# A change to a kernel

A Trainium2 kernel in raw Bass. Each change is traced through the code before it is run; then its result is given, and at the end why.

## The inputs

From the reference program:

~~~python
kernel_name = 'mk_gps_d2_gnn_r8_1495c2'
~~~

The reference program's inputs, by name, type and shape:

~~~text
x: float32 [6250, 256]
src: int32 [200000]
dst: int32 [200000]
edge_type_8: int32 [200000]
node_type_4: int32 [6250]
L0_gnn_k_linears: float32 [4, 256, 256]
L0_gnn_q_linears: float32 [4, 256, 256]
L0_gnn_v_linears: float32 [4, 256, 256]
L0_gnn_a_linears: float32 [4, 256, 256]
L0_gnn_relation_att: float32 [8, 4, 64, 64]
L0_gnn_relation_msg: float32 [8, 4, 64, 64]
L0_gnn_relation_pri: float32 [8, 4]
L0_gnn_skip: float32 [4]
L0_mix_Wqkv: float32 [1536, 256]
L0_mix_Wout: float32 [256, 512]
L0_mix_bout: float32 [256]
L0_ffn_attention_mask: float32 [8, 1, 1, 512]
L0_ffn_wr: float32 [256, 1]
L0_ffn_br: float32 [1]
L0_ffn_w1: float32 [256, 1024]
L0_ffn_b1: float32 [1024]
L0_ffn_w2: float32 [1024, 256]
L0_ffn_b2: float32 [256]
L1_gnn_W1: float32 [256, 64]
L1_gnn_b1: float32 [64]
L1_gnn_g1: float32 [64]
L1_gnn_be1: float32 [64]
L1_gnn_W2: float32 [64, 2]
L1_gnn_b2: float32 [2]
L1_gnn_g2: float32 [2]
L1_gnn_be2: float32 [2]
L1_gnn_Wd: float32 [2, 256]
L1_gnn_bd: float32 [256]
L1_mix_w_norm1: float32 [256]
L1_mix_w_qkv: float32 [256, 768]
L1_mix_w_out: float32 [256, 256]
L1_mix_b_out: float32 [256]
L1_mix_w_norm2: float32 [256]
L1_ffn_Wr: float32 [256, 8]
L1_ffn_br: float32 [8]
L1_ffn_W1: float32 [8, 256, 256]
L1_ffn_b1: float32 [8, 256]
L1_ffn_g1: float32 [8, 256]
L1_ffn_be1: float32 [8, 256]
L1_ffn_m1: float32 [8, 256]
L1_ffn_v1: float32 [8, 256]
L1_ffn_W2: float32 [8, 256, 256]
L1_ffn_b2: float32 [8, 256]
L1_ffn_g2: float32 [8, 256]
L1_ffn_be2: float32 [8, 256]
L1_ffn_m2: float32 [8, 256]
L1_ffn_v2: float32 [8, 256]
L1_ffn_Wo: float32 [8, 256, 256]
L1_ffn_bo: float32 [8, 256]
~~~

## The kernel

This version passes the check below. Parts that the changes do not touch are left out, as marked.

~~~python
from contextlib import ExitStack
import numpy as np
import concourse.bass as bass
from concourse import mybir
F32 = mybir.dt.float32
I32 = mybir.dt.int32
U32 = mybir.dt.uint32
ALU = mybir.AluOpType
ACT = mybir.ActivationFunctionType
AX = mybir.AxisListType
P = 128
N = 6250
# ... lines 13 to 15 left out
NP = NT * P
NB = 50
BW = 126
RB = 13
T = RB * P
G = 8
GROUPS = 208
FULL = E // P
REST = E - FULL * P
NEG = -1.0e30
R, H, DK = 8, 4, 64
C_CNT, C_LAST, C_M, C_EX, C_V = 0, 1, 2, 6, 10
CW = C_V + D
class Chain:
    def __init__(self, eng, sem):
        self.eng, self.sem, self.n, self.base = eng, sem, 0, 0
# ... lines 32 to 41 left out
        self.outer, self.per = self.n, per
# ... lines 43 to 48 left out
def wait_after(eng, sems, i, s, back=0, per=1, less=0):
    j = s - back
    count = (i + j // len(sems) + 1) * per - less
    if not (isinstance(count, int) and count <= 0):
        eng.wait_ge(sems[j % len(sems)], count)
def wait_count(eng, sem, count):
    if not (isinstance(count, int) and count <= 0):
        eng.wait_ge(sem, count)
def in_turns(eng, groups, slots, parts, peeled=1):
    most = max(ahead for ahead, _ in parts)
    least = min(ahead for ahead, _ in parts)
    assert most <= slots and least >= -slots and groups % slots == 0
    def written_out(turns):
        for k in turns:
            for ahead, part in parts:
                if 0 <= k + ahead < groups:
                    part((k + ahead) // slots, (k + ahead) % slots)
    written_out(range(-most, peeled * slots))
    with eng.Fori(peeled, groups // slots - 1) as i:
        for s in range(slots):
            for ahead, part in parts:
                part(i + (s + ahead) // slots, (s + ahead) % slots)
    written_out(range(groups - slots, groups - least))
def index_tables(nc, sem, bank, c, dram, src, dst, etype):
    with ExitStack() as ctx:
        def sbt(name, shape, dt=F32):
            return ctx.enter_context(nc.sbuf_tensor(name, shape, dt))
        raw = sbt("raw_edges", [P, 4, RB, P], I32)
        prev_i = sbt("prev_i", [P, RB], I32)
# ... lines 78 to 86 left out
        wide, wide_i = sbt("block_steps", [P, NB]), sbt("block_steps_i", [P, NB], I32)
        first = sbt("first_step", [P, NB])
# ... lines 89 to 94 left out
        slot_i = sbt("carry_slot_i", [P, 1], I32)
        tile_f = sbt("tile_f", [P, RB])
        tile_i = sbt("tile_i", [P, RB], I32)
        blk = sbt("blk", [P, RB])
        blk_i = sbt("blk_i", [P, RB], I32)
# ... lines 100 to 106 left out
        cols = sbt("cols_s", [P, T // G, 3, G], F32)
        ends = sbt("ends_s", [P, T // G, 2, G], F32)
        loaded, filled, dve, tabled, counted, spread = (sem(x) for x in (
            "edges_loaded", "edges_filled", "index_chain", "tile_rows_written", "tiles_counted", "tile_counts_spread"))
        ready, gathered, turned, copied, stored = (sem(x) for x in (
# ... lines 112 to 116 left out
        def _(sp):
            sp.wait_ge(filled, 3)
            for n, (a, off) in enumerate(((dst, 0), (dst, 1), (src, 0), (etype, 0))):
                sp.dma_start(raw[:, n, 0:12, :], a[off:off + 12 * P * P].rearrange("(b p j) -> p b j", p=P, j=P)).then_inc(loaded, 16)
                rows = FULL - 12 * P
                sp.dma_start(raw[0:rows, n, 12, :],
                             a[off + 12 * P * P:off + FULL * P].rearrange("(p j) -> p j", j=P)).then_inc(loaded, 16)
                sp.dma_start(raw[rows:rows + 1, n, 12, 0:REST - off],
                             a[FULL * P + off:E].rearrange("(a j) -> a j", a=1)).then_inc(loaded, 16)
            last = dst[0:FULL * P].rearrange("(t j) -> t j", j=P)[:, P - 1:P]
            sp.dma_start(prev_i[1:P, 0:1], last[0:P - 1, :], allow_slow_non_contiguous=True).then_inc(loaded, 16)
            for b in range(1, RB):
                rows = min(P, FULL - (b * P - 1))
                sp.dma_start(prev_i[0:rows, b:b + 1], last[b * P - 1:b * P - 1 + rows, :],
                             allow_slow_non_contiguous=True).then_inc(loaded, 16)
# ... lines 132 to 140 left out
            sp.dma_start(dram["blocks"].rearrange("(b p) -> p b", p=P), blk_i[:], allow_slow_non_contiguous=True).then_inc(stored, 16)
            sp.wait_ge(copied, RB)
            sp.dma_start(dram["cols"].rearrange("p k c g -> p (k c g)"),
                         cols[:].rearrange("p k c g -> p (k c g)")).then_inc(stored, 16)
# ... lines 145 to 148 left out
        def _(v):
# ... lines 150 to 153 left out
            v.wait_ge(loaded, 16 * (12 + RB))
# ... lines 155 to 176 left out
            ch.link(v.tensor_scalar(last[:], bank[0][:, 0:NB], -1.0, float(T - 1), ALU.mult, ALU.add))
# ... lines 178 to 183 left out
            ch.link(v.tensor_tensor_scan(first[:], wide[:], c["zero"][:, 0:NB], 0.0, ALU.add, ALU.add))
            ch.link(v.tensor_tensor(first[:], first[:], wide[:], ALU.subtract))
            ch.done(v.memset(shift[:, 0:1], 0.0))
            ch.done(v.tensor_tensor(shift[:, 1:NB], last[:, 0:NB - 1], first[:, 1:NB], ALU.subtract))
# ... lines 188 to 190 left out
            ch.done(v.tensor_tensor(cmp[:], first[:, 1:NB].unsqueeze(1).broadcast_to([P, RB, NB - 1]),
# ... lines 192 to 204 left out
            ch.link(v.tensor_scalar(final[:], tile_f[:], -1.0, float(T - 1), ALU.mult, ALU.add))
# ... lines 206 to 214 left out
            v.wait_ge(gathered, 16 * RB)
# ... lines 216 to 229 left out
            for b in range(RB):
                v.wait_ge(turned, b + 1)
                k0, k1 = b * P // G, (b + 1) * P // G
                for x in range(5):
                    o = (ends if x % 2 else cols)[:, k0:k1, x // 2, :]
                    if x < 2:
                        o = o.bitcast(I32)
# ... lines 237 to 241 left out
        def _(g):
            g.wait_ge(ready, 1)
            g.wait_ge(tabled, 16)
            for b in range(RB):
                g.indirect_dma_start(out=st[:, b, :, :].rearrange("p c j -> p (c j)"), out_offset=None,
                                     in_=dram["tile_rows"],
                                     in_offset=bass.IndirectOffsetOnAxis(ap=tile_i[:, b:b + 1].bitcast(U32), axis=0)
                                     ).then_inc(gathered, 16)
        @block.tensor
        def _(t):
# ... lines 252 to 254 left out
            t.wait_ge(gathered, 16 * RB)
            t.wait_ge(inblock, 1)
            for b in range(RB):
# ... lines 258 to 261 left out
                ins.then_inc(turned, 1)
def constants(nc, sb, sem):
    ident = sb("ident", [P, P])
    iota_i = sb("iota_i", [P, P], I32)
    iota = sb("iota", [P, P])
    pcol_i = sb("pcol_i", [P, 1], I32)
    pcol = sb("pcol", [P, 1])
    tile_no_i = sb("tile_no_i", [P, RB], I32)
# ... lines 270 to 294 left out
def layernorm_turned(nc, sem, name, bank, c, x_dram, xt, xn_dram=None):
    with ExitStack() as ctx:
        def sbt(nm, shape, dt=F32):
            return ctx.enter_context(nc.sbuf_tensor(f"{name}_{nm}", shape, dt))
# ... lines 299 to 308 left out
        x_in, stats_made, var_ready, sd_ready, rs_ready, xn_ready, turned, taken, stored = (
            pair(n) for n in ("x_in", "stats", "var", "sd", "rs", "xn", "turned", "taken", "stored"))
# ... lines 311 to 313 left out
        rows = x_dram.rearrange("(g t p) d -> g p t d", p=P, t=LT)
        @block.sync
        def _(sp):
            with sp.Fori(0, groups // 2) as i:
                for s in range(2):
                    sp.wait_ge(xn_ready[s], i * LT)
                    sp.dma_start(x[:, s], rows[bass.ds(i * 2 + s, 1)].rearrange("g p t d -> (g p) t d")
                                 ).then_inc(x_in[s], 16)
        @block.gpsimd
        def _(g):
            if xn_dram is not None:
                out = xn_dram.rearrange("(g t p) d -> g p t d", p=P, t=LT)
                with g.Fori(0, groups // 2) as i:
# ... lines 327 to 333 left out
        def _(v):
# ... lines 335 to 343 left out
            def normalise(i, s):
# ... lines 345 to 347 left out
                wait_after(v, turned, i, s, 2)
# ... lines 349 to 353 left out
            def take(i, s):
                wait_after(v, turned, i, s)
# ... lines 356 to 363 left out
            in_turns(v, groups, 2, ((0, normalise), (1, statistics), (-1, take)))
        @block.scalar
        def _(a):
            a.wait_ge(eps_ready, 1)
            with a.Fori(0, groups // 2) as i:
# ... lines 369 to 373 left out
        def _(t):
            with t.Fori(0, groups // 2) as i:
                for s in range(2):
# ... lines 377 to 382 left out
                    ins.then_inc(turned[s], 1)
def edge_node_tables(nc, sem, bank, c, xt, w, dram):
    with ExitStack() as ctx:
        def sbt(nm, shape, dt=F32):
            return ctx.enter_context(nc.sbuf_tensor(f"tb_{nm}", shape, dt))
# ... lines 388 to 395 left out
        types = sbt("types", [P, 2, P], I32)
# ... lines 397 to 412 left out
        def _(sp):
# ... lines 414 to 427 left out
            with sp.Fori(0, NT // 2) as i:
# ... lines 429 to 433 left out
        def _(g):
            def store(i, s):
# ... lines 436 to 442 left out
            in_turns(g, NT, 2, ((0, store),))
# ... lines 444 to 447 left out
        def _(v):
# ... lines 449 to 452 left out
            for cc in range(2):
                for half in range(2):
                    b = cc * 2 + half
                    v.wait_ge(w_turned, b + 1)
                    rr = slice(half * 4, half * 4 + 4)
# ... lines 458 to 485 left out
            in_turns(v, NT, 2, ((1, take_kv), (2, masked_rows), (0, low)))
        @block.scalar
        def _(a):
            def take_q(i, s):
                wait_after(a, q_made, i, s)
                wait_after(a, q_stored, i, s, 2, per=16)
                a.activation(q[:, s, :], bank[0][:, 0:D], ACT.Copy).then_inc(q_taken[s], 1)
            def high(i, s):
                wait_after(a, stored, i, s, 2, per=16)
                for n in range(4):
                    wait_after(a, table_made, i, s, per=8, less=6 - 2 * n)
                    kind, cc = n // 2, n % 2
                    a.activation(tab[:, s, 4:8, kind * D + cc * P:kind * D + cc * P + P],
                                 bank[2 + (2 * n + 1) % 6][:].rearrange("p (r n) -> p r n", r=4), ACT.Copy
                                 ).then_inc(high_taken[s], 1)
            in_turns(a, NT, 2, ((1, take_q), (0, high)))
        @block.tensor
        def _(t):
# ... lines 504 to 526 left out
                wait_after(t, kv_taken, i, s)
                for m in range(8):
                    n, half = m // 2, m % 2
                    kind, cc = n // 2, n % 2
                    taken = (low_taken, high_taken)[half]
                    if m < 6:
                        wait_after(t, taken, i, s, 1, per=4)
                    else:
                        wait_after(t, taken, i, s, per=4, less=3)
                    t.matmul(bank[2 + m % 6][:], kv[:, s, kind, cc, :],
                             rt[:, cc, kind, half * 4:half * 4 + 4, :].rearrange("p r n -> p (r n)"),
                             start=True, stop=True).then_inc(table_made[s], 1)
            in_turns(t, NT, 2, ((1, project), (0, relate)))
SLOTS = 4
KC = D - C_V
PACK = G // 2
BITS = 6
def blocks_of(eng, packed, k):
    word = eng.value_load(packed[0:1, bass.ds(k, 1)], min_val=0, max_val=2 ** (PACK * BITS) - 1)
    return [((word >> (n * BITS)) & (2 ** BITS - 1)).with_bounds(min_val=0, max_val=NB - 1) for n in range(PACK)]
def pack_blocks(v, ch, blocks, packed_f, packed):
    four = blocks[:].rearrange("p (m n) -> p m n", n=PACK)
    ch.link(v.tensor_copy(packed_f[:], four[:, :, PACK - 1]))
    for n in range(PACK - 2, -1, -1):
# ... lines 551 to 556 stand in the diff
        def slots(nm):
            return [sem(f"ae_{nm}{s}") for s in range(SLOTS)]
# ... lines 559 to 565 stand in the diff
        ohs = sbt("edge_hot", [P, G, P])
        sc = sbt("scores", [P, SLOTS, G * H])
        fwd = sbt("fwd", [G * H, P])
# ... lines 569 to 610 stand in the diff
            sp.wait_ge(acc_stored, 32)
        @block.gpsimd
        def _(g):
            def gather(i, s, n):
                g.indirect_dma_start(out=kv[:, s, n, :], out_offset=None, in_=dram["table"],
                                     in_offset=bass.IndirectOffsetOnAxis(ap=index[:, s, n:n + 1].bitcast(U32), axis=0)
# ... lines 617 to 628 stand in the diff
                            wait_alone(g, gate)
                        gather(i, s, n)
        @block.vector
        def _(v):
            def turn(i, s, scores, rest, adds):
                iz, sz = i + (s + 1) // SLOTS, (s + 1) % SLOTS
                ia, sa = i + (s - 1) // SLOTS, (s - 1) % SLOTS
                if adds:
                    ka = ia * SLOTS + sa
                    at = blocks_of(v, packed, ka)
                def add(n):
                    if not adds:
                        return
                    v.wait_ge(sum_copied, ka * PACK + n + 1)
                    if n or not isinstance(ka, int) or ka:
                        v.wait_ge(sum_added, ka * PACK + n)
                    o = acc[:, bass.ds(at[n], 1), :].rearrange("p b n -> p (b n)")
                    v.tensor_tensor(o, o, step_sums[:, n, :], ALU.add).then_inc(sum_added, 1)
                if scores:
                    wait_after(v, gathered, iz, sz, per=16 * G)
                    wait_after(v, expanded, iz, sz)
                    k_ = kv[:, sz, :, 0:D]
                    v.tensor_tensor(k_, k_, psum[:, 0:4, :].rearrange("p b (t d) -> p (b t) d", d=D),
# ... lines 652 to 658 stand in the diff
                add(0)
                if rest:
                    wait_after(v, swept, i, s, per=2, less=1)
                    v.tensor_tensor_scan(mx[:, ::-1], mk[:, s, 1:P + 1][:, ::-1], fwd[:, ::-1], NEG, ALU.add, ALU.max
                                         ).then_inc(swept[s], 1)
                add(1)
                if rest:
                    wait_after(v, swept, i, s, per=2)
                    v.tensor_tensor(diff[:], st, mx[:], ALU.subtract).then_inc(maxed[s], 1)
                if scores:
                    wait_after(v, multiplied, iz, sz)
                    wait_after(v, turned, iz, sz, SLOTS)
                    v.tensor_reduce(sc[:, sz, :], kv[:, sz, :, 0:D].rearrange("p g (h d) -> p g h d", d=DK), AX.X, ALU.add
                                    ).then_inc(scored[sz], 1)
                add(2)
                if rest:
                    wait_after(v, back, i, s)
                    v.tensor_tensor(kv[:, s, :, KC + C_M:KC + C_EX],
                                    bank[6][:, P:P + G * H].rearrange("p (g h) -> p g h", h=H),
                                    col[:, s, 1, :].unsqueeze(2).broadcast_to([P, G, H]), ALU.mult).then_inc(weighted[s], 1)
                add(3)
                if rest:
                    wait_after(v, exps, i, s)
                    vv = kv[:, s, :, D:2 * D].rearrange("p g (h d) -> p g h d", h=H)
                    v.tensor_tensor(vv, vv, kv[:, s, :, KC + C_EX:KC + C_V].unsqueeze(3).broadcast_to([P, G, H, DK]),
                                    ALU.mult).then_inc(weighted[s], 1)
            ch = Chain(v, pack_chain)
            v.tensor_scalar(less_p[:], c["pcol"][:], -1.0, None, ALU.mult).then_inc(place_ready, 1)
# ... lines 687 to 693 stand in the diff
            with v.Fori(1, ITER - 1) as i:
                for s in range(SLOTS):
                    turn(i, s, True, True, True)
            for s in range(SLOTS):
                turn(ITER - 1, s, s + 1 < SLOTS, True, True)
            turn(ITER, 0, False, False, True)
        @block.scalar
        def _(a):
            def copy(i, s):
                k = i * SLOTS + s
                if not isinstance(k, int) or k:
                    a.wait_ge(sum_added, k * PACK)
                    a.wait_ge(carry_stored, k * 16)
                for n in range(PACK):
                    a.wait_ge(sum_made, k * PACK + n + 1)
                    a.activation(step_sums[:, n, :], bank[4 + n % 2][:, 0:CW], ACT.Copy).then_inc(sum_copied, 1)
            def exponents(i, s):
                wait_after(a, back, i, s)
                a.activation(kv[:, s, :, KC + C_EX:KC + C_V], bank[7][:, 0:G * H].rearrange("p (g h) -> p g h", h=H),
                             ACT.Exp).then_inc(exps[s], 1)
            def store(i, s):
                k = i * SLOTS + s
                a.wait_ge(sum_copied, k * PACK + PACK)
                a.dma_start(dram["carry"][bass.ds(k * G, G)].rearrange("(m x) n -> x m n", x=2), step_sums[BW:P, :, :]
# ... lines 718 to 735 stand in the diff
                wait_after(a, node_hot, i, s, per=2, less=1)
# ... lines 737 to 743 stand in the diff
            at = []
            def look_up(i, s):
                at[:] = [t.snap(x) for x in blocks_of(t, packed, i * SLOTS + s)]
            def expand(i, s):
                wait_after(t, node_hot, i, s, per=2)
                wait_after(t, multiplied, i, s, 1)
                for n in range(G):
                    ins = t.matmul(bank[n // 2][:, (n % 2) * D:(n % 2 + 1) * D], oht[:, s, n * P:(n + 1) * P],
                                   qb[:, bass.ds(at[n // 2], 1), :].rearrange("p b d -> p (b d)"), start=True, stop=True)
                ins.then_inc(expanded[s], 1)
            def turn(i, s):
                wait_after(t, scored, i, s)
                wait_after(t, maxed, i, s, 1)
                wait_after(t, weighted, i, s, 1, per=2, less=1)
                t.transpose(bank[6][0:G * H, 0:P], sc[:, s, :], c["ident"][:]).then_inc(turned[s], 1)
            def turn_back(i, s):
                wait_after(t, maxed, i, s)
                wait_after(t, exps, i, s, 1)
                wait_alone(t, t_gate)
                t.transpose(bank[7][:, 0:G * H], diff[:], c["ident"][0:G * H, 0:G * H])
                t.transpose(bank[6][:, P:P + G * H], mx[:], c["ident"][0:G * H, 0:G * H]).then_inc(back[s], 1)
            def total(i, s):
                k = i * SLOTS + s
                wait_after(t, marked, i, s, per=2)
                wait_after(t, edge_hot, i, s)
                wait_after(t, exps, i, s)
                wait_after(t, weighted, i, s, per=2)
                for n in range(G):
                    m = n // 2
                    if n % 2 == 0 and (not isinstance(k, int) or k * PACK + m > 1):
# ... lines 774 to 779 left out
            t.wait_ge(packed_ready, 1)
            in_turns(t, GROUPS, SLOTS, ((2, look_up), (0, turn), (-1, total), (0, turn_back), (2, expand)))
BIG = float(1 << 24)
TOP = NB * BW - 1
def merge_carried(nc, sem, psum, bank, c, dram, xt_kept, xt):
    with ExitStack() as ctx:
        def sbt(nm, shape, dt=F32):
            return ctx.enter_context(nc.sbuf_tensor(f"mc_{nm}", shape, dt))
# ... lines 788 to 791 left out
        gi, si = sbt("gi", [P, 1], I32), sbt("si", [P, 1], I32)
# ... lines 793 to 797 left out
        (rows_in, keys_in, zeroed, zstored, dve, indexed, node_in, merged, scattered, tri_made) = (
            sem(f"mc_{n}") for n in ("rows_in", "keys_in", "zeroed", "zstored", "dve", "indexed", "node_in", "merged",
# ... lines 800 to 805 left out
        assert T == GROUPS * G
        @block.sync
        def _(sp):
# ... lines 809 to 813 left out
            with sp.Fori(0, RB) as b:
                sp.wait_ge(merged, b)
                sp.dma_start(row[:], dram["carry"][bass.ds(b * P, P), :]).then_inc(rows_in, 16)
# ... lines 817 to 822 left out
        def _(g):
# ... lines 824 to 828 left out
            with g.Fori(0, RB) as b:
# ... lines 830 to 841 left out
        def _(v):
            ch = Chain(v, dve)
            v.wait_ge(tri_made, 2)
            with v.Fori(0, RB) as b:
# ... lines 846 to 858 left out
                v.wait_ge(rows_in, b * 16 + 16)
# ... lines 860 to 894 left out
        def _(a):
            with a.Fori(0, RB) as b:
# ... lines 897 to 901 left out
        def _(t):
            with t.Fori(0, RB) as b:
# ... lines 904 to 915 left out
def mix0_matrix(nc, sem, psum, bank, c, xt, wqkv, wout, wmix, xt_kept):
    INNER = MH * DK
    with ExitStack() as ctx:
        def sbt(nm, shape, dt=F32):
            return ctx.enter_context(nc.sbuf_tensor(f"m0_{nm}", shape, dt))
# ... lines 921 to 936 left out
        w_in, turned, taken, eps_ready, dve, xs_ready, projected, centred, squared, var_ready, sd_ready = sems(
            "w_in", "turned", "taken", "eps_ready", "dve", "xs_ready", "projected", "centred", "squared", "var_ready", "sd_ready")
# ... lines 939 to 950 left out
        def _(t):
            t.wait_ge(w_in, 32)
            for n in range(4):
# ... lines 954 to 956 left out
                ins.then_inc(turned, 1)
            for n in range(2):
# ... lines 959 to 961 left out
                ins.then_inc(turned, 1)
# ... lines 963 to 979 left out
            in_turns(t, NT, 2, ((2, project), (0, add)))
# ... lines 981 to 991 left out
        def _(a):
            a.wait_ge(eps_ready, 1)
            with a.Fori(0, NI) as i:
# ... lines 995 to 999 left out
        def _(g):
            def copy(i, s):
# ... lines 1002 to 1009 left out
            in_turns(g, NT, 2, ((2, copy), (1, square)))
        @block.vector
        def _(v):
            ch = Chain(v, dve)
            v.memset(eps[:], EPS_IN).then_inc(eps_ready, 1)
            for n in range(4):
                v.wait_ge(turned, n + 1)
                v.tensor_copy(wt[:, :, n * 2 * P:(n + 1) * 2 * P].rearrange("p c (f n) -> p f c n", f=2),
                              bank[n].rearrange("p (f c n) -> p f c n", f=2, c=2)).then_inc(taken, 1)
            for n in range(2):
                v.wait_ge(turned, 5 + n)
# ... lines 1021 to 1044 left out
            in_turns(v, NT, 2, ((0, variance), (1, centre), (0, norm)))
# ... lines 1046 to 1058 left out
def after_attention(nc, sem, psum, bank, c, xt, wmix, w, dram, x_in, x_out, dinv):
    with ExitStack() as ctx:
        def sbt(nm, shape, dt=F32):
            return ctx.enter_context(nc.sbuf_tensor(f"aa_{nm}", shape, dt))
        def sems(*names):
            return (sem(f"aa_{n}") for n in names)
        S = 5
# ... lines 1066 to 1069 left out
        types = sbt("types", [P, S, P], I32)
        mask = sbt("mask", [P, S, 4, P])
        rows = sbt("rows", [P, S, CW])
# ... lines 1073 to 1080 left out
        w_in, sg_ready, wa_ready, loaded, agg_ready, turned, aggt_ready, am_ready, xs_ready, made, out_ready, stored = sems(
            "w_in", "sg_ready", "wa_ready", "loaded", "agg_ready", "turned", "aggt_ready", "am_ready", "xs_ready",
# ... lines 1083 to 1088 left out
        def _(sp):
# ... lines 1090 to 1093 left out
            def load(i, s):
                k = i * S + s
                wait_count(sp, out_ready, k - S + 1)
                sp.dma_start(rows[:, s, :], dram["sums"][bass.ds(k * P, P), :]).then_inc(slot_in[s], 16)
# ... lines 1098 to 1100 left out
            in_turns(sp, NT, S, ((0, load),))
        @block.gpsimd
        def _(g):
            def copy(i, s):
# ... lines 1105 to 1107 left out
            def store(i, s):
# ... lines 1109 to 1111 left out
            in_turns(g, NT, S, ((2, copy), (0, store)))
# ... lines 1113 to 1115 left out
        def _(a):
            a.wait_ge(w_in, 64)
            a.activation(sg[:], skip[:], ACT.Sigmoid).then_inc(sg_ready, 1)
            def take(i, s):
                k = i * S + s
                wait_count(a, turned, k + 1)
                wait_count(a, am_ready, k - S + 1)
                a.activation(aggt[:, s, :], bank[s][:, 0:D], ACT.Copy).then_inc(aggt_ready, 1)
            in_turns(a, NT, S, ((0, take),))
# ... lines 1125 to 1127 left out
        def _(v):
# ... lines 1129 to 1133 left out
            def divide(i, s):
# ... lines 1135 to 1137 left out
                wait_count(v, turned, k - S + 1)
                v.tensor_scalar(den[:, s, :], rows[:, s, C_EX:C_V], 1e-30, None, ALU.max).then_inc(dve, 1)
# ... lines 1140 to 1143 left out
                v.tensor_copy(cnt[:, bass.ds(k, 1)], rows[:, s, 0:1]).then_inc(dve, 1)
                wait_count(v, dve, 4 * k + 4)
                v.tensor_tensor(agg[:, s].rearrange("p (h d) -> p h d", h=H),
                                rows[:, s, C_V:CW].rearrange("p (h d) -> p h d", h=H),
# ... lines 1148 to 1164 left out
            in_turns(v, NT, S, ((2, divide), (1, by_type), (1, residual), (0, finish)))
# ... lines 1166 to 1172 left out
        def _(t):
            t.wait_ge(wa_ready, 1)
            def turn(i, s):
# ... lines 1176 to 1179 left out
                t.transpose(bank[s][:, P:D], agg[:, s, P:D], c["ident"][:]).then_inc(turned, 1)
# ... lines 1181 to 1190 left out
            in_turns(t, NT, S, ((2, turn), (1, product)))
# ... lines 1192 to 1195 left out
def routed_ffn(nc, sem, psum, bank, c, xt, w, dram, x_in, xn_in, x_out):
# ... lines 1197 to 1199 left out
    with ExitStack() as ctx:
        def sbt(nm, shape, dt=F32):
            return ctx.enter_context(nc.sbuf_tensor(f"rf_{nm}", shape, dt))
# ... lines 1203 to 1208 left out
        tile_i = sbt("node_i", [P, NT], I32)
# ... lines 1210 to 1217 left out
        before, tot, coef, more = sbt("before", [P, NT]), sbt("tot", [P, NT]), sbt("coef", [P, NT]), sbt("more", [P, 1])
        ht = sbt("ht", [P, 2, FC, 2 * P])
        y = sbt("y", [P, NT, D])
        S = 5
        xr, xn, o = (sbt(n, [P, S, D]) for n in ("xr", "xn", "o"))
        router_in, w1_in, w2_in, scored, dve, iota_made, tri_made = sems(
# ... lines 1224 to 1257 left out
        def _(t):
# ... lines 1259 to 1288 left out
            ins.then_inc(scored, 1)
# ... lines 1290 to 1315 left out
        def _(v):
# ... lines 1317 to 1321 left out
            v.wait_ge(scored, 1)
# ... lines 1323 to 1417 left out
def layernorm_first_product(nc, sem, bank, c, x_dram, xt, xn_dram, w1, y_dram, dinv, rs1):
    with ExitStack() as ctx:
        def sbt(nm, shape, dt=F32):
            return ctx.enter_context(nc.sbuf_tensor(f"lp_{nm}", shape, dt))
# ... lines 1422 to 1435 left out
        x_in, stats_made, var_ready, sd_ready, rs_ready, xn_ready, turned, taken, stored = (
# ... lines 1437 to 1441 left out
        rows = x_dram.rearrange("(g t p) d -> g p t d", p=P, t=LT)
        @block.sync
        def _(sp):
            sp.dma_start(wf[:], w1.rearrange("(c p) n -> p c n", p=P)).then_inc(w_in, 16)
            def load(i, s):
                wait_after(sp, xn_ready, i, s, 2, per=LT)
                sp.dma_start(x[:, s], rows[i * 2 + s]).then_inc(x_in[s], 16)
            spelled_out(groups, 2, ((0, load),))
        @block.gpsimd
        def _(g):
            out = xn_dram.rearrange("(g t p) d -> g p t d", p=P, t=LT)
            y_out = y_dram.rearrange("(g t p) d -> g p t d", p=P, t=LT)
            def store(i, s):
# ... lines 1455 to 1464 left out
        def _(v):
# ... lines 1466 to 1474 left out
            def normalise(i, s):
# ... lines 1476 to 1478 left out
                wait_after(v, turned, i, s, 2)
# ... lines 1480 to 1484 left out
            def take(i, s):
                wait_after(v, turned, i, s)
                first = (i * 2 + s) * LT * P
# ... lines 1488 to 1527 left out
        def _(t):
            t.wait_ge(w_in, 16)
            def turn(i, s):
# ... lines 1531 to 1536 left out
                ins.then_inc(turned[s], 1)
# ... lines 1538 to 1547 left out
def gcn_edges_and_mix1(nc, sem, psum, bank, c, dram, table, out, xt, w, xn_in, x_in, r_out, rs1):
    W = HID
    S = 4
    TURNS = GROUPS // 2
    with ExitStack() as ctx:
        def sbt(nm, shape, dt=F32):
            return ctx.enter_context(nc.sbuf_tensor(f"g1_{nm}", shape, dt))
        def sems(*names):
            return (sem(f"g1_{n}") for n in names)
        def slots(nm):
            return [sem(f"g1_{nm}{s}") for s in range(S)]
# ... lines 1559 to 1563 left out
        index = sbt("index", [P, S, G], I32)
        place = sbt("place", [P, S, G])
        hot = sbt("hot", [P, S, G, P])
        step_sums = sbt("step_sums", [P, S, PACK, W])
        blocks = sbt("blocks", [1, T // 2], I32)
        packed_f, packed = sbt("packed_f", [1, T // G]), sbt("packed", [1, T // G], I32)
# ... lines 1570 to 1588 left out
        first_ends_in, ends_in, index_ready, place_ready = sems("first_ends_in", "ends_in", "index_ready", "place_ready")
        gathered, hot_made, made, copied = (slots(n) for n in ("gathered", "hot_made", "made", "copied"))
# ... lines 1591 to 1600 left out
        def run(eng, edges, first, second, between=None):
# ... lines 1602 to 1611 left out
        def _(sp):
# ... lines 1613 to 1623 left out
            sp.wait_ge(added, GROUPS * PACK)
# ... lines 1625 to 1630 left out
        def _(g):
            def gather(i, m):
                g.wait_ge(index_ready, i * S + m + 1)
                wait_count(g, made[m], i)
                wait_alone(g, gate)
                for n in range(G):
                    g.indirect_dma_start(out=row[:, m, n, :], out_offset=None, in_=table,
                                         in_offset=bass.IndirectOffsetOnAxis(
                                             ap=index[:, m, n:n + 1].bitcast(U32), axis=0)).then_inc(gathered[m], 16)
# ... lines 1640 to 1646 left out
        def _(t):
            def sums(i, s):
                for ii, m in groups_of(i, s):
                    t.wait_ge(hot_made[m], ii + 1)
                    t.wait_ge(gathered[m], ii * 16 * G + 16 * G)
# ... lines 1652 to 1700 left out
        def _(a):
            def columns_of(k, m):
                a.activation(index[:, m, :], ends[:, bass.ds(k, 1), 0, :].rearrange("p k g -> p (k g)").bitcast(I32), ACT.Copy
                             ).then_inc(index_ready, 1)
# ... lines 1705 to 1710 left out
            def copy(i, s):
                for ii, m in groups_of(i, s):
                    if not isinstance(ii, int) or ii + 1 < GROUPS // S:
                        a.wait_ge(gathered[m], ii * 16 * G + 16 * G)
# ... lines 1715 to 1720 left out
            def columns(i, s):
                k = i * 2 + s
                wait_count(a, projected, k - 1)
                a.activation(xs[:, s], xt[:, :, bass.ds(k * P, P)], ACT.Copy).then_inc(xs_ready, 1)
# ... lines 1725 to 1737 left out
            def store(i, s):
# ... lines 1739 to 1741 left out
            def take(i, s):
# ... lines 1743 to 1745 left out
                a.activation(qt[:, s], bank[4 + 3 * s][:, 0:D], ACT.Copy).then_inc(qt_ready, 1)
# ... lines 1747 to 1759 left out
        def _(v):
# ... lines 1761 to 1781 left out
            def back(i, s):
                for ii, m in groups_of(i, s):
                    k = ii * S + m
                    at = blocks_of(v, packed, k)
                    v.wait_ge(copied[m], ii + 1)
                    for n in range(PACK):
                        wait_count(v, added, k * PACK + n)
                        o_ = acc[:, bass.ds(at[n], 1), :].rearrange("p b n -> p (b n)")
                        v.tensor_tensor(o_, o_, step_sums[:, m, n, :], ALU.add).then_inc(added, 1)
# ... lines 1791 to 1858 left out
        def sbt(nm, shape, dt=F32):
            return ctx.enter_context(nc.sbuf_tensor(f"{name}_{nm}", shape, dt))
# ... lines 1861 to 1933 left out
def layernorm_with_graph(nc, sem, name, bank, c, r_dram, zn, w_graph, xt, x_out):
    with ExitStack() as ctx:
        def sbt(nm, shape, dt=F32):
            return ctx.enter_context(nc.sbuf_tensor(f"{name}_{nm}", shape, dt))
# ... lines 1938 to 1948 left out
        stats_made, var_ready, sd_ready, rs_ready, xn_ready, turned, taken = (
# ... lines 1950 to 1953 left out
        rows = r_dram.rearrange("(g t p) d -> g p t d", p=P, t=LT)
        out = x_out.rearrange("(g t p) d -> g p t d", p=P, t=LT)
        @block.sync
        def _(sp):
            for n in range(2):
                sp.dma_start(vec[:, n, :], w_graph[n].unsqueeze(0).broadcast_to([P, D])).then_inc(w_in, 16)
            def load(i, s):
# ... lines 1961 to 1963 left out
                sp.dma_start(x[:, k % 3], rows[k]).then_inc(x_in[k % 3], 16)
            spelled_out(groups, 2, ((0, load),))
        @block.gpsimd
        def _(g):
            def store(i, s):
# ... lines 1969 to 1975 left out
        def _(v):
# ... lines 1977 to 1995 left out
            def normalise(i, s):
# ... lines 1997 to 2000 left out
                wait_after(v, turned, i, s, 2)
# ... lines 2002 to 2008 left out
        def _(a):
# ... lines 2010 to 2014 left out
            def take(i, s):
                wait_after(a, turned, i, s)
                first = (i * 2 + s) * LT * P
                for cc in range(2):
                    for n in range(3):
                        w = min(2, LT - 2 * n)
                        a.activation(xt[:, cc, first + 2 * n * P:first + (2 * n + w) * P].rearrange("p (t n) -> p t n", n=P),
                                     bank[3 * s + n][:, 0:w * D].rearrange("p (t c n) -> p t c n", c=2, n=P)[:, :, cc, :],
                                     ACT.Copy).then_inc(taken[s], 1)
            spelled_out(groups, 2, ((0, root), (-2, take)))
        @block.tensor
        def _(t):
            def turn(i, s):
# ... lines 2028 to 2033 left out
                ins.then_inc(turned[s], 1)
            spelled_out(groups, 2, ((0, turn),))
def gcn_edges_narrow(nc, sem, psum, bank, c, dram, zt, sums):
    W = 2
    S = 2
    groups = -(-(FULL + 1) // (G * S)) * S
    with ExitStack() as ctx:
        def sbt(nm, shape, dt=F32):
            return ctx.enter_context(nc.sbuf_tensor(f"gn_{nm}", shape, dt))
        def slots(nm):
            return [sem(f"gn_{nm}{s}") for s in range(S)]
# ... lines 2045 to 2047 left out
        tiles, places = sbt("tiles", [P, RB, 2, P]), sbt("places", [P, RB, 2, P])
        cols = sbt("cols", [P, 3, T])
# ... lines 2050 to 2055 left out
        less_p = sbt("less_partition", [P, 1])
        ends_in, chain, split, turned, kept, low_stored, less_ready, ready, summed = (
            sem(f"gn_{n}") for n in ("ends_in", "chain", "split", "turned", "kept", "low_stored", "less_ready", "ready",
# ... lines 2059 to 2064 left out
        def _(sp):
# ... lines 2066 to 2068 left out
            sp.dma_start(dram["low"].rearrange("(b p) j -> p b j", p=P), places[:, :, 1, :]).then_inc(low_stored, 16)
# ... lines 2070 to 2076 left out
        def _(a):
            a.wait_ge(less_ready, 1)
            def hot(i, s):
                wait_after(a, row_in, i, s, per=16)
                a.activation(row[:, s, :], row[:, s, :], ACT.Square, bias=less_p[:]).then_inc(row_hot[s], 1)
# ... lines 2082 to 2091 left out
        def _(g):
            g.wait_ge(ready, 1)
            def distance(i, s):
                wait_after(g, spread_made, i, s, S)
                first = (i * S + s) * G
# ... lines 2097 to 2102 left out
        def _(t):
            t.wait_ge(split, 1)
            for b in range(RB):
# ... lines 2106 to 2109 left out
                ins.then_inc(turned, 1)
# ... lines 2111 to 2131 left out
        def _(v):
            ch = Chain(v, chain)
            v.tensor_scalar(less_p[:], c["pcol"][:], -1.0, None, ALU.mult).then_inc(less_ready, 1)
# ... lines 2135 to 2140 left out
            for b in range(RB):
                v.wait_ge(turned, b + 1)
# ... lines 2143 to 2146 left out
            def choose(i, s):
                first = (i * S + s) * G
# ... lines 2149 to 2171 left out
def expert_mixture(nc, sem, psum, bank, c, xt, w, x_in, out):
    with ExitStack() as ctx:
        def sbt(nm, shape, dt=F32):
            return ctx.enter_context(nc.sbuf_tensor(f"em_{nm}", shape, dt))
# ... lines 2176 to 2196 left out
        rows = x_in.rearrange("(t p) d -> p t d", p=P)
        ROW_LAST = N - (NT - 2) * P
        @block.sync
        def _(sp):
# ... lines 2201 to 2210 left out
            with sp.Fori(0, NI) as i:
                sp.wait_ge(started, i * 2)
                sp.dma_start(x[:], rows[:, bass.ds(i * 2, 2), :]).then_inc(x_in_sem, 16)
# ... lines 2214 to 2364 left out
def stage(build, nc, *args):
    taken = []
    def sem(name):
        taken.append(nc.alloc_semaphore(name=name))
        return taken[-1]
# ... lines 2370 to 2373 left out
def graph_network(nc, args, out):
# ... lines 2375 to 2380 left out
    dram = dict(
        tile_rows=scratch("tile_rows", (T, 5 * P)), rel_rows=scratch("rel_rows", (T, P)),
        mask=scratch("run_ends", (T, H, P + 1)), keys=scratch("carry_keys", (T,)), blocks=scratch("step_blocks", (T,), I32),
        cols=scratch("edge_columns", (P, T // G, 3, G)), ends=scratch("edge_ends", (P, T // G, 2, G)), table=scratch("edge_table", (R * NP, 2 * D)),
# ... lines 2385 to 2440 left out
~~~

## The check

Each version is built for the chip and then run in the instruction-level simulator with its race detector on. The run must end, and the outputs must be finite and agree with the reference within bounds. A version can fail by a data race, a semaphore race, a deadlock, NaN or inf, wrong values, a read of memory that it has not written, or a refusal by the build. The simulator fills memory that was never written with NaN and refuses most reads of bytes that still belong to an earlier tile.

## Change 1, to the kernel above

~~~diff
--- before.py
+++ after.py
@@ -551,6 +551,7 @@
         ch.link(v.scalar_tensor_tensor(packed_f[:], packed_f[:], float(2 ** BITS), four[:, :, n], ALU.mult, ALU.add))
     ch.link(v.tensor_copy(packed[:], packed_f[:]))
 def attention_edges(nc, sem, psum, bank, c, dram):
+    CHUNK = 16
     with ExitStack() as ctx:
         def sbt(nm, shape, dt=F32):
             return ctx.enter_context(nc.sbuf_tensor(f"ae_{nm}", shape, dt))
@@ -559,7 +560,8 @@
         qb = sbt("q", [P, NB, D])
         acc = sbt("acc", [P, NB, CW])
         kv = sbt("kv", [P, SLOTS, G, 2 * D])
-        index = sbt("index", [P, SLOTS, G])
+        chunk = sbt("chunk", [P, 2 * CHUNK, 3, G])
+        index = sbt("index", [P, SLOTS, G], I32)
         col = sbt("col", [P, SLOTS, 2, G])
         mk = sbt("mask", [G * H, SLOTS, P + 1])
         oht = sbt("node_hot", [P, SLOTS, G * P])
@@ -569,42 +571,53 @@
         mx = sbt("max", [G * H, P])
         diff = sbt("diff", [G * H, P])
         step_sums = sbt("step_sums", [P, PACK, CW])
-        blocks = sbt("blocks", [1, T // 2], I32)
-        packed_f, packed = sbt("packed_f", [1, T // G]), sbt("packed", [1, T // G], I32)
+        blocks = step_sums[0:1].rearrange("p m n -> p (m n)")[:, 0:T // 2].bitcast(I32)
+        packed_f = step_sums[0:1].rearrange("p m n -> p (m n)")[:, T // 2:T // 2 + T // G]
+        packed = sbt("packed", [1, T // G], I32)
         less_p = sbt("less_partition", [P, 1])
         q_in, blocks_in, cleared, place_ready = (sem(f"ae_{n}") for n in ("q_in", "blocks_in", "cleared", "place_ready"))
         pack_chain, packed_ready = sem("ae_pack_chain"), sem("ae_packed_ready")
-        index_in, rows_in, loaded, gathered, node_hot, expanded, scored, turned = (
-            slots(n) for n in ("index_in", "rows_in", "loaded", "gathered", "node_hot", "expanded", "scored", "turned"))
+        rows_in, loaded, gathered, node_hot, expanded, scored, turned = (
+            slots(n) for n in ("rows_in", "loaded", "gathered", "node_hot", "expanded", "scored", "turned"))
         maxed, back, exps, weighted, edge_hot, marked = (
             slots(n) for n in ("maxed", "back", "exps", "weighted", "edge_hot", "marked"))
         multiplied, swept, edge_far = slots("multiplied"), slots("swept"), slots("edge_far")
         sum_made, sum_added, sum_copied = (sem(f"ae_{n}") for n in ("sum_made", "sum_added", "sum_copied"))
         carry_stored, acc_stored, gate = sem("ae_carry_stored"), sem("ae_acc_stored"), sem("ae_gate")
         t_gate = sem("ae_tensor_gate")
+        chunk_in, index_ready, col_ready = (sem(f"ae_{n}") for n in ("chunk_in", "index_ready", "col_ready"))
         block = ctx.enter_context(nc.Block())
         ITER = GROUPS // SLOTS
         @block.sync
         def _(sp):
-            sp.dma_start(blocks[:], dram["blocks"].rearrange("(m x) -> m x", x=2)[:, 0:1].rearrange("m x -> x m"),
+            sp.dma_start(blocks, dram["blocks"].rearrange("(m x) -> m x", x=2)[:, 0:1].rearrange("m x -> x m"),
                          allow_slow_non_contiguous=True).then_inc(blocks_in, 16)
             for b in range(NB):
                 sp.dma_start(qb[:, b, :], dram["q"][b * BW:b * BW + P, :]).then_inc(q_in, 16)
-            with sp.Fori(0, ITER) as i:
+            def chunk_load(n):
+                sp.dma_start(chunk[:, (n % 2) * CHUNK:(n % 2 + 1) * CHUNK].rearrange("p k c g -> p (k c g)"),
+                             dram["cols"][:, n * CHUNK:(n + 1) * CHUNK].rearrange("p k c g -> p (k c g)")
+                             ).then_inc(chunk_in, 16)
+            def rows(i):
                 for s in range(SLOTS):
                     k = i * SLOTS + s
-                    sp.wait_ge(gathered[s], i * 16 * G)
-                    sp.dma_start(index[:, s], dram["cols"][:, bass.ds(k, 1), 0].rearrange("p k g -> p (k g)")
-                                 ).then_inc(index_in[s], 16)
-                    sp.wait_ge(expanded[s], i)
+                    wait_count(sp, expanded[s], i)
                     sp.dma_start(oht[:, s, :], dram["rel_rows"][bass.ds(k * G, G)].rearrange("g n -> (g n)")
                                  .unsqueeze(0).broadcast_to([P, G * P])).then_inc(rows_in[s], 16)
-                    sp.wait_ge(weighted[s], i * 2)
-                    sp.wait_ge(edge_hot[s], i)
-                    sp.dma_start(col[:, s], dram["cols"][:, bass.ds(k, 1), 1:3].rearrange("p k c g -> p (k c) g")
-                                 ).then_inc(loaded[s], 16)
+                    wait_count(sp, weighted[s], i * 2)
                     sp.dma_start(mk[:, s, :], dram["mask"][bass.ds(k * G, G)].rearrange("g h n -> (g h) n")
                                  ).then_inc(loaded[s], 16)
+            chunk_load(0)
+            for n in range(GROUPS // CHUNK):
+                if n + 1 < GROUPS // CHUNK:
+                    sp.wait_ge(chunk_in, 16 * n + 16)
+                    wait_count(sp, col_ready, CHUNK * n)
+                    wait_count(sp, index_ready, CHUNK * n)
+                    chunk_load(n + 1)
+                if n == 0:
+                    rows(0)
+                with sp.Fori(max(1, n * CHUNK // SLOTS), (n + 1) * CHUNK // SLOTS) as i:
+                    rows(i)
             sp.wait_ge(sum_added, GROUPS * PACK)
             for a, b in ((0, 112), (112, BW)):
                 sp.dma_start(dram["sums"][0:NB * BW].rearrange("(b p) n -> p b n", p=BW)[a:b], acc[a:b]).then_inc(acc_stored, 16)
@@ -617,12 +630,12 @@
                                      ).then_inc(gathered[s], 16)
             g.memset(acc[:], 0.0).then_inc(cleared, 1)
             for s in range(SLOTS):
-                g.wait_ge(index_in[s], 16)
+                g.wait_ge(index_ready, s + 1)
                 for n in range(G):
                     gather(0, s, n)
             with g.Fori(1, ITER) as i:
                 for s in range(SLOTS):
-                    g.wait_ge(index_in[s], i * 16 + 16)
+                    g.wait_ge(index_ready, i * SLOTS + s + 1)
                     for n in range(G):
                         if n % 2 == 0:
                             g.wait_ge(sum_made, ((i - 1) * SLOTS + s) * PACK + n // 2 + 1)
@@ -652,7 +665,8 @@
                                     ALU.mult).then_inc(multiplied[sz], 1)
                 if rest:
                     wait_after(v, turned, i, s)
-                    wait_after(v, loaded, i, s, per=32)
+                    v.wait_ge(col_ready, i * SLOTS + s + 1)
+                    wait_after(v, loaded, i, s, per=16)
                     wait_after(v, back, i, s, 1)
                     st = bank[6][0:G * H, 0:P]
                     v.tensor_tensor_scan(fwd[:], mk[:, s, 0:P], st, NEG, ALU.add, ALU.max).then_inc(swept[s], 1)
@@ -687,7 +701,7 @@
             v.wait_ge(cleared, 1)
             v.wait_ge(blocks_in, 16)
             pack_blocks(v, ch, blocks, packed_f, packed)
-            v.tensor_copy(packed_f[:, 0:1], packed_f[:, 0:1]).then_inc(packed_ready, 1)
+            v.tensor_copy(less_p[0:1], less_p[0:1]).then_inc(packed_ready, 1)
             turn(-1, SLOTS - 1, True, False, False)
             for s in range(SLOTS):
                 turn(0, s, True, True, s > 0)
@@ -718,18 +732,33 @@
                             ).then_inc(carry_stored, 16)
             def mark(i, s):
                 wait_after(a, scored, i, s)
-                wait_after(a, loaded, i, s, per=32)
+                a.wait_ge(col_ready, i * SLOTS + s + 1)
                 a.activation(kv[:, s, :, KC + C_LAST], col[:, s, 1, :], ACT.Copy).then_inc(marked[s], 1)
                 a.activation(kv[:, s, :, KC + C_CNT], c["ones"][:, 0:G], ACT.Copy).then_inc(marked[s], 1)
             def places(i, s):
                 k = i * SLOTS + s
-                wait_after(a, loaded, i, s, per=32)
+                a.wait_ge(col_ready, k + 1)
                 wait_count(a, sum_made, k * PACK)
                 for n in range(G):
                     a.activation(ohs[:, n, :], c["iota"][:], ACT.Square, bias=col[:, s, 0, n:n + 1], scale=-1.0
                                  ).then_inc(edge_far[s], 1)
                 wait_after(a, edge_far, i, s, per=G)
                 a.activation(ohs[:], ohs[:], ACT.Relu, bias=c["ones"][:, 0:1], scale=-1.0).then_inc(edge_hot[s], 1)
+            def in_chunk(k, c):
+                at = k % (2 * CHUNK) if isinstance(k, int) else (k & (2 * CHUNK - 1)).with_bounds(min_val=0, max_val=2 * CHUNK - 1)
+                return chunk[:, bass.ds(at, 1), c, :].rearrange("p k c g -> p (k c) g")
+            def indices(i, s):
+                k = i * SLOTS + s
+                a.wait_ge(chunk_in, (k // CHUNK + 1) * 16 if isinstance(k, int) else ((k >> 4) + 1) * 16)
+                wait_after(a, gathered, i, s, SLOTS, per=16 * G)
+                a.activation(index[:, s, :], in_chunk(k, slice(0, 1)).rearrange("p c g -> p (c g)").bitcast(I32), ACT.Copy
+                             ).then_inc(index_ready, 1)
+            def columns(i, s):
+                k = i * SLOTS + s
+                a.wait_ge(index_ready, k + 1)
+                wait_after(a, weighted, i, s, SLOTS, per=2)
+                wait_after(a, edge_hot, i, s, SLOTS)
+                a.activation(col[:, s], in_chunk(k, slice(1, 3)), ACT.Copy).then_inc(col_ready, 1)
             def nodes(i, s):
                 wait_after(a, rows_in, i, s, per=16)
                 a.activation(oht[:, s, :], oht[:, s, :], ACT.Square, bias=less_p[:]).then_inc(node_hot[s], 1)
@@ -737,7 +766,7 @@
                 a.activation(oht[:, s, :], oht[:, s, :], ACT.Relu, bias=c["ones"][:, 0:1], scale=-1.0
                              ).then_inc(node_hot[s], 1)
             a.wait_ge(place_ready, 1)
-            in_turns(a, GROUPS, SLOTS, ((-1, copy), (0, exponents), (-1, store), (0, places), (1, mark), (3, nodes)))
+            in_turns(a, GROUPS, SLOTS, ((-1, copy), (0, exponents), (-1, store), (0, places), (1, columns), (1, mark), (4, indices), (3, nodes)))
             a.wait_ge(carry_stored, GROUPS * 16)
         @block.tensor
         def _(t):
~~~

### Trace

1. The diff, hunk by hunk.
- `CHUNK = 16` is added. `chunk` [P, 32, 3, 8] is added, and `index` changes from F32 to I32.
- `blocks` and `packed_f` become views of partition 0 of `step_sums`. The semaphores `index_in[s]` go; `chunk_in`, `index_ready` and `col_ready` come.
- SP loads `dram["cols"]` 16 groups at a time into two halves of `chunk`. `rows(i)` keeps only the `oht` and `mk` loads. The waits on `gathered[s]` and `edge_hot[s]` leave SP.
- GpSimd waits on `index_ready`.
- Vector and Scalar wait on `col_ready`; `loaded` counts 16 a trip, not 32.
- The instruction that increments `packed_ready` becomes `v.tensor_copy(less_p[0:1], less_p[0:1])`.
- Scalar gains `columns` (ahead 1) and `indices` (ahead 4).

2. Aliased views. T = 13*128 = 1664, so `blocks` takes words 0..831 and `packed_f` words 832..1039. Partition 0 of `step_sums` holds 4*CW words. D is 256 (two 128-wide halves), so CW = 266 and the row has 1064. They fit, without overlapping each other. Could Scalar's `copy` overwrite them before packing ends? `copy(0,0)` waits `sum_made >= 1`. That comes from Tensor's `total`, and Tensor begins with `t.wait_ge(packed_ready, 1)`. The `packed_ready` instruction stands after `ch.link(v.tensor_copy(packed[:], packed_f[:]))` on Vector. `Chain.link` is not printed; its ordering role here is the one `packed` already needed. The path through Tensor protects the alias.

3. Space. Added: `chunk`, 32*3*8*4 = 3072 bytes. Removed: `blocks` 3328 and `packed_f` 832. `index` keeps 4-byte elements. The sum falls by 1088 bytes.

4. `chunk` halves. n=0: `chunk_load(0)`, wait `chunk_in >= 16`, `chunk_load(1)` into half 1, `rows(0)`, then i = 1..3. n=1: wait `chunk_in >= 32`, `col_ready >= 16`, `index_ready >= 16`, then `chunk_load(2)` into half 0, whose groups 0..15 have been read by both. n=11 loads chunk 12; n=12 only runs i = 48..51. 13*16 = 208 groups. Only one load is in flight on `chunk_in` at a time, so no wait can be met by a mixture of two DMAs.

5. Does SP starve Scalar? `indices(32)` runs at turn 28 and needs `chunk_in >= 48`. SP issues `chunk_load(2)` after `rows(3)`, which waits `weighted[s] >= 6` (groups 8..11), and after `col_ready >= 16`, given at turn 14. Turn 14 is reached without chunk 2, since chunks 0 and 1 serve groups 0..31. The same 14-turn margin repeats each chunk. No cycle appears there.

6. Scalar's own order at turn k: `copy(k-1)`, `exponents(k)`, `store(k-1)`, `places(k)`, `columns(k+1)`, `mark(k+1)`, `indices(k+4)`, `nodes(k+3)`. `indices(4)` waits `gathered[0] >= 128`; group 0's gather needs only `index_ready >= 1`, raised at k = -4. `columns(k+1)` waits on `weighted` and `edge_hot` of group k-3, both due earlier. `most <= slots` is 4 <= 4. The last loop trip, i = 50, s = 3, calls `indices(51, 3)`, group 207. Progress holds.

7. Slot reuse. `index[:, s]` is rewritten only after all eight gathers of the slot's last group. `col[:, s]` is rewritten after both `weighted` increments (the first is on Vector's reader) and `edge_hot` (`places`). `mark` also reads it, on Scalar itself and before `places` of the same group, so the `edge_hot` wait covers it. `mk` still has its `weighted` wait, and one 16 per trip matches `per=16`.

8. Index values. Column 0 of `cols` was written through `bitcast(I32)`, and the copy goes I32 to I32. Scalar computes in fp32; row numbers stay below 8*NP, about 51 thousand, far below 2^24. They are exact. The expression `k & 31` is bounded to 0..31, and `(k >> 4) + 1` times 16 gives the correct chunk count: k = 15 gives 16, k = 16 gives 32.

9. The replaced trigger. Who else touches `less_p`? It is written by `v.tensor_scalar(less_p[:], ...).then_inc(place_ready, 1)`. Scalar does `a.wait_ge(place_ready, 1)` once, then `nodes` reads `bias=less_p[:]`, all 128 partitions. Now Vector writes `less_p[0:1]` a second time, after `v.wait_ge(cleared, 1)`, `v.wait_ge(blocks_in, 16)` and the packing chain. `place_ready` was raised before that write and says nothing about it.

10. Does another wait order Scalar's first reads against this write? Run Scalar's start. k=-4: `indices(0,0)` waits `chunk_in >= 16`; its `gathered` count is 0, so skipped. k=-3: `indices(0,1)`, then `nodes(0,0)`, which waits `rows_in[0] >= 16` and issues the Square with `bias=less_p[:]`. k=-2: `indices(0,2)`, `nodes(0,1)`. Only at k=-1 does `mark(0,0)` wait on `scored`, a Vector increment from after the copy. `rows_in` comes from SP, which in `rows(0)` has waited only on `chunk_in >= 16`; the counts on `expanded` and `weighted` are 0. `chunk_in` comes from SP's own DMAs. Nothing in that path passes through Vector's packing.

11. Might the copy be harmless because it stores the same value? The value is unchanged, so the numbers would stay right. But it is a write by one engine and a read by another of the same bytes of partition 0, with no semaphore between. The skill's architecture page says engines synchronise only through semaphores. SP issues the blocks load and 50 `q` loads before the rows, so the copy may well come earlier in time, yet elapsed time is no ordering. Before the change this instruction wrote `packed_f`, which no other engine read. The conflict is new.

12. Weighing. Chunks, slots, counts, the alias and the turn order are closed by printed waits. What stays open is Vector's rewrite of `less_p[0:1]` against Scalar's `nodes(0,0)` and `nodes(0,1)`, unordered on every schedule. The forecast is a data race on `less_p`, with a remaining chance that the detector lets this pair through.

Verdict before the run: it fails with a data race (chance of passing: 23 in 100).

### Result

The version failed with a data race.

~~~text
RaceCondition: Single-core race (core 0)
READ(ae_less_partition) without proper synchronization with prior op WRITE(ae_less_partition) which is DVE instruction #1054, but this READ is only synchronized with DVE instructions through #1048.
Prior Instruction I-3565 : DVE TensorCopy wait:S[ae_pack_chain]>=5 out=[dt.float32@ae_less_partition_set:[[1, 1], [1, 1]]] in=[dt.float32@ae_less_partition_set:[[1, 1], [1, 1]]]  update:S[ae_packed_ready]++1
Current Instruction I-4589 : ACT Activation wait:S[ae_rows_in0]>=16 out=[dt.float32@ae_node_hot_set:[[4096, 128], [1, 1024]]] in=[dt.float32@ae_node_hot_set:[[4096, 128], [1, 1024]], dt.float32@ae_less_partition_set:[[1, 128], [1, 1]], 1, 0] func=ActivationFunctionType.Square  update:S[ae_node_hot0]++1
~~~

## Trying a fix

Steps 9 to 12 found this: ACT I-4589, released by `ae_rows_in0` >= 16, reads `ae_less_partition`, synchronised with DVE only through #1048, while I-3565 (#1054) rewrites partition 0. The packed trigger needs a destination Scalar touches only after `packed_ready`; `packed_f` is one, by step 2.

~~~diff
--- before.py
+++ after.py
@@ -702,5 +702,5 @@
             v.wait_ge(blocks_in, 16)
             pack_blocks(v, ch, blocks, packed_f, packed)
-            v.tensor_copy(less_p[0:1], less_p[0:1]).then_inc(packed_ready, 1)
+            v.tensor_copy(packed_f[:, 0:1], packed_f[:, 0:1]).then_inc(packed_ready, 1)
             turn(-1, SLOTS - 1, True, False, False)
             for s in range(SLOTS):
~~~

`less_p` is then written once, before `place_ready`, so the early `nodes` reads are covered. The trigger now writes a word of `step_sums`; Scalar's first `copy` reaches it only through `sum_made`, which Tensor raises after `packed_ready`. The wait `ae_pack_chain` >= 5 keeps it behind the packing. Counts and space do not change. The remaining risk is a second race or a wrong count in the chunk loads, hidden so far; the printed waits speak against it. Chance of passing: 84 in 100.

The patched version deadlocked.

~~~text
DeadlockException: Deadlock detected!
simulate(): machine quiescent with 14 timeline(s) still parked — deadlock:
  Core 0: ACT waits for SP, SP waits for ACT.
  The program has branches, so an instruction said to be still to come may never run.
  Core 0: ACT is stuck at I-4959 (Activation, kernel.py:764): ae_rows_in0 (Sem108) is 64 and must be >= 80. SP I-2342 (DMACopy, kernel.py:605) would add 16, but comes 6 instructions after I-2326, where SP is stuck; 11 more instructions would add to it.
  Core 0: SP is stuck at I-2326 (EventSemaphore, just before kernel.py:598): ae_col_ready (Sem181) is 15 and must be >= 16. ACT I-4835 (Activation, kernel.py:761) adds 1 on each pass of its loop, and ACT is stuck in that loop at I-4959; 6 more instructions would add to it.
[cut]
~~~

### A second try, on top of the first

The `less_p` race no longer shows; a deadlock it hid does. SP, at n = 4/4 = 1 loads past, holds at `ae_col_ready` 15, needing 16 before `chunk_load(2)`. The sixteenth increment is `columns` of group 15, in ACT's turn 14. ACT is in turn 13, in `nodes` of group 16: `ae_rows_in0` is 64, four trips, and must be 80. That load is `rows(4)`, which SP issues only after the wait. Step 5 counted what `indices` needs but not `nodes`, three turns ahead. The change put the chunk wait before every chunk's first `rows`. Thus `rows(4 * n)` must precede that wait. By turn 16 * n - 2 only groups up to 16 * n are needed from earlier `nodes`, and these are then issued. The same order serves every n.

~~~diff
--- before.py
+++ after.py
@@ -610,4 +610,5 @@
             chunk_load(0)
             for n in range(GROUPS // CHUNK):
+                rows(n * CHUNK // SLOTS)
                 if n + 1 < GROUPS // CHUNK:
                     sp.wait_ge(chunk_in, 16 * n + 16)
@@ -615,7 +616,5 @@
                     wait_count(sp, index_ready, CHUNK * n)
                     chunk_load(n + 1)
-                if n == 0:
-                    rows(0)
-                with sp.Fori(max(1, n * CHUNK // SLOTS), (n + 1) * CHUNK // SLOTS) as i:
+                with sp.Fori(n * CHUNK // SLOTS + 1, (n + 1) * CHUNK // SLOTS) as i:
                     rows(i)
             sp.wait_ge(sum_added, GROUPS * PACK)
~~~

`rows(4 * n)` waits at most for both `weighted` increments of group 16 * n - 1, due in turn 16 * n - 1, whose `indices` reach group 16 * n + 3, still in chunk n. The next chunk is first needed in turn 16 * n + 12, so no cycle remains there. Trips stay 52: one written out and three looped per chunk. Half reuse keeps its waits. The risk is the added unrolled code or a further race not reached before. Chance of passing: 85 in 100.

The patched version passed the check.

The runs confirm both mends together: the trigger back on `packed_f`, and one `rows` trip ahead of each chunk wait. The first was run alone, which ended the race report and left the deadlock. The patched version was not run on a chip. It cures both faults. `chunk_load(n + 1)` now also stands behind `rows(4 * n)`.

Try 2's "every chunk's first `rows`" is false at n = 12, where the `if` skips the waits. Its "at n = 4/4 = 1 loads past" should read n = 1. The first forecast's "the printed waits speak against it" failed in the deadlock.

## Why change 1 failed

The rule for the race, from the first message, is that a read must be synchronized with the prior write; the Trainium skill's architecture page agrees that engines synchronise only through semaphores. Before the change `less_p` had one write, and `place_ready` ordered it.

The rule for the deadlock is that a producer's wait must be satisfiable without anything that the producer issues only after it. Before the change SP loaded `oht` in each trip with no wait on the columns of a later turn, so `nodes` could look three groups ahead.

The rewrite of `less_p[0:1]` stores the value already there, so a chip's numbers are likely unharmed by the race; that was not run. The wait cycle is in the program's own order, and a chip would be expected to hang on it.

The trace in hindsight. The forecast of a data race was right. Steps 9 and 10 decided it and hold.

Step 5 is false at "Turn 14 is reached without chunk 2" and at "No cycle appears there", step 6 at "Progress holds", and step 12 in counting the turn order as closed by printed waits. The second run showed it: the deadlock lay behind the race and appeared once the race was gone. Step 5's margin of 14 turns is that of `indices` alone.

Step 8's size rests on left-out NT; step 2's chain ordering rests on left-out `link`, though the wait `ae_pack_chain` >= 5 in the message supports it. That `total` raises `sum_made`, on which step 2 and the first try rest for the alias, stands in the left-out lines 774 to 779.

To carry over. When a signalling instruction is retargeted to a buffer another engine already reads, check that each read is ordered by a wait either after the new write or before it. When a producer queue gains waits, run each of the consumer's look-ahead parts (here `nodes`, three ahead) against the held-back loads.
